# A change to a kernel

A Trainium2 kernel in raw Bass for eight cores. Each change is traced through the code before it is run; then its result is given, and at the end why.

## The inputs

From the reference program:

~~~python
kernel_name = 'mk_recurrent_d1_jaxref_1024_a2216e'
def setup_inputs(seed: int = 0):
    np.random.seed(seed)
    _w = jnp.asarray
    def _L0_attn_setup():
        import jax, jax.numpy as jnp
        import numpy as np
        import math
        from functools import partial
        N_HEAD = 16
        CHUNK = 64
        key = jax.random.key(seed)
        ks = jax.random.split(key, 5)
        B, T, D = (4, 4096, 1024)
        s = 0.02
        return {'x': jax.random.normal(ks[0], (B, T, D), jnp.float32), 'Wq': jax.random.normal(ks[1], (D, D), jnp.float32) * s, 'Wk': jax.random.normal(ks[2], (D, D), jnp.float32) * s, 'Wv': jax.random.normal(ks[3], (D, D), jnp.float32) * s, 'Wo': jax.random.normal(ks[4], (D, D), jnp.float32) * s, 'alpha_raw': jnp.zeros((1, N_HEAD, 1, 1), jnp.float32), 'beta_raw': jnp.zeros((1, N_HEAD, 1, 1), jnp.float32)}
    _L0_attn_in = _L0_attn_setup()
    def _L0_ffn_setup():
        import math
        import jax, jax.numpy as jnp
        import numpy as np
        B, T, D = (4, 4096, 1024)
        H = 16
        HD = D // H
        CAP = int(4096 * 0.125)
        DFF = int(D * 4 * 2 / 3)
        EPS = 1e-06
        def rmsnorm(x, g):
            return x * jax.lax.rsqrt(jnp.mean(x * x, axis=-1, keepdims=True) + EPS) * g
        key = jax.random.key(seed)
        ks = jax.random.split(key, 9)
        s = lambda k, shape: jax.random.normal(k, shape, jnp.float32) * 0.02
        return {'x': jax.random.normal(ks[0], (B, T, D), jnp.float32), 'w_router': s(ks[1], (D,)), 'W_qkv': s(ks[2], (3 * D, D)), 'W_out': s(ks[3], (D, D)), 'g1': jnp.ones((D,), jnp.float32), 'g2': jnp.ones((D,), jnp.float32), 'W1': s(ks[4], (DFF, D)), 'W2': s(ks[5], (DFF, D)), 'W3': s(ks[6], (D, DFF))}
    _L0_ffn_in = _L0_ffn_setup()
    _d = {
        "L0_attn_x": _L0_attn_in["x"],
        "L0_attn_Wq": _L0_attn_in["Wq"],
        "L0_attn_Wk": _L0_attn_in["Wk"],
        "L0_attn_Wv": _L0_attn_in["Wv"],
        "L0_attn_Wo": _L0_attn_in["Wo"],
        "L0_attn_alpha_raw": _L0_attn_in["alpha_raw"],
        "L0_attn_beta_raw": _L0_attn_in["beta_raw"],
        "L0_ffn_w_router": _L0_ffn_in["w_router"],
        "L0_ffn_W_qkv": _L0_ffn_in["W_qkv"],
        "L0_ffn_W_out": _L0_ffn_in["W_out"],
        "L0_ffn_g1": _L0_ffn_in["g1"],
        "L0_ffn_g2": _L0_ffn_in["g2"],
        "L0_ffn_W1": _L0_ffn_in["W1"],
        "L0_ffn_W2": _L0_ffn_in["W2"],
        "L0_ffn_W3": _L0_ffn_in["W3"],
    }
    _x0 = _d["L0_attn_x"]
    _d["L0_attn_x"] = jax.random.normal(jax.random.fold_in(jax.random.key(seed), 1), (16, 2048, 1024), dtype=_x0.dtype)
    del _x0
    return _d
~~~

## The kernel

This version passes the check below. Parts that the changes do not touch are left out, as marked.

~~~python
from contextlib import ExitStack
import numpy as np
import concourse.bass as bass
import concourse.mybir as mybir
from concourse.bass_utils import run_bass_kernel_spmd
from concourse.bass_core_rust import IndirectOffsetOnAxis
F32 = mybir.dt.float32
BF16 = mybir.dt.bfloat16
I32 = mybir.dt.int32
U8 = mybir.dt.uint8
AF = mybir.ActivationFunctionType
ALU = mybir.AluOpType
AX = mybir.AxisListType
NEG = -1e30
DTSZ = {F32: 4, BF16: 2, I32: 4}
class Arena:
    def __init__(self, ap, nbytes):
        self.ap = ap
        self.nbytes = nbytes
        self.off = 0
    def mark(self):
        return self.off
    def reset(self, mark=0):
        self.off = mark
    def al(self, shape, dtype):
        sz = DTSZ[dtype]
        free = 1
        for d in shape[1:]:
            free *= d
        nb = free * sz
        off = (self.off + 127) & ~127
        assert off + nb <= self.nbytes, f"arena overflow: need {nb} at {off}, cap {self.nbytes}"
        self.off = off + nb
        v = self.ap[:, off:off + nb].bitcast(dtype)
        if len(shape) == 3:
            v = v.rearrange("p (a b) -> p a b", a=shape[1])
        elif len(shape) == 4:
            v = v.rearrange("p (a b c) -> p a b c", a=shape[1], b=shape[2])
        if shape[0] < 128:
            v = v[0:shape[0]]
        return v
class Signals:
    def __init__(self, sem):
        self.sem = sem
        self.n = dict.fromkeys(sem, 0)
        self.at = {}
    def restart(self):
        self.n = dict.fromkeys(self.sem, 0)
    def up(self, name, inst, by=1):
        inst.then_inc(self.sem[name], by)
        self.n[name] += by
    def mark(self, label, name):
        self.at[label] = (self.sem[name], self.n[name])
    def of(self, *label):
        return self.at.get(label, (None, 0))
class Counting:
    def __getattr__(self, name):
        return self._call
    def _call(self, *args, **kw):
        return self
SEMS = {
# ... lines 62 to 70 left out
def build_program(cfg):
    T = cfg["T"]
    R = cfg["R"]
    D = 1024
    H = 16
    DH = 64
    C = 64
    NCH = T // C
    NT = T // 128
    CAP = T // 4
    NCAP = CAP // 128
    DFFP = cfg["DFFP"]
    KFF = DFFP // 128
    NF = 4 * (H // 2)
    SLABS = 5
    GROUPS = NCH // 4 + 1
    NP = H // 2
    LV = 6
    WIN = 8
    nc = bass.Bass("TRN2", target_bir_lowering=False, detect_race_conditions=True)
    def ext(name, shape, dt=F32):
        return nc.dram_tensor(name, shape, dt, kind="ExternalInput").ap()
    def internal(name, shape, dt=F32):
        return nc.dram_tensor(name, shape, dt, kind="Internal").ap()
# ... lines 95 to 112 left out
    y_out = nc.dram_tensor("y", [R, T, D], F32, kind="ExternalOutput").ap()
# ... lines 114 to 124 left out
    def sbf(n, s, d=F32):
        return ctx.enter_context(nc.sbuf_tensor(n, s, d))
    with ctx:
# ... lines 128 to 148 left out
        fine_sb = sbf("fine_sb", [128, NT])
        cnt_sb = sbf("cnt_sb", [128, 3, NT])
        rki32 = [sbf(f"rki32_{i}", [128, NT], I32) for i in range(R)]
        idx_sb = [sbf(f"idx_sb{i}", [128, NCAP], I32) for i in range(R)]
        prs_sb = sbf("prs_sb", [128, NCAP, 8])
        pbn_sb = sbf("pbn_sb", [128, NCAP, 2, 6])
        pmv_sb = sbf("pmv_sb", [128, NCAP, 2])
        fst_sb = sbf("fst_sb", [128, NCAP, 4])
        fmax_sb = [sbf(f"fmax_sb{i}", [128, 2]) for i in range(4)]
        fsum_sb = [sbf(f"fsum_sb{i}", [128, 2]) for i in range(4)]
        frec_sb = [sbf(f"frec_sb{i}", [128, 2]) for i in range(4)]
        ARENA_KB = 186
        AR = sbf("AR", [128, ARENA_KB * 1024], U8)
        ar = Arena(AR[:], ARENA_KB * 1024)
        wk_sb = ar.al([128, 8, D], BF16)
        wv_sb = ar.al([128, 8, D], BF16)
        wq_sb = ar.al([128, 8, D], BF16)
        wo_sb = ar.al([128, 8, D], BF16)
        base = ar.mark()
        xnT = [ar.al([128, 8, 512], BF16) for _ in range(3)]
        qT_sb = [ar.al([128, NP, 512], BF16) for _ in range(2)]
        ksq_sb = ar.al([128, NP, C], F32)
        kss_sb = ar.al([128, NP], F32)
        krn_sb = ar.al([128, NP], F32)
        kn_sb = [ar.al([128, NP, C], BF16) for _ in range(2)]
        ka_sb = [ar.al([128, NP, C], BF16) for _ in range(2)]
        kT_sb = [ar.al([128, NP, C], BF16) for _ in range(2)]
        NL_sb = [[ar.al([128, 2, NP, C], BF16) for _ in range(2)] for _ in range(2)]
        U_sb = [ar.al([128, NP, C], BF16) for _ in range(2)]
        v_sb = [ar.al([128, NP, C], BF16) for _ in range(2)]
        vb_sb = [ar.al([128, NP, C], BF16) for _ in range(2)]
        W_sb = ar.al([128, NP, C], BF16)
        Mt_sb = ar.al([128, NP, C], BF16)
        Mn_sb = ar.al([128, NP, C], BF16)
        sm_sb = ar.al([128, NP, C], F32)
        smax_sb = ar.al([128, NP], F32)
        ssum_sb = ar.al([128, NP], F32)
        srec_sb = ar.al([128, NP], F32)
        attn_sb = ar.al([128, NP, C], BF16)
        attnT_sb = ar.al([128, NP, C], BF16)
        coT_sb = [ar.al([128, NP, 128], BF16) for _ in range(2)]
        st_sb = [ar.al([128, D], BF16) for _ in range(2)]
        beside = ar.mark()
        x_t = [ar.al([128, D], F32) for _ in range(4)]
        xnb_t = [ar.al([128, D], BF16) for _ in range(2)]
        prod_t = [ar.al([128, D], BF16) for _ in range(2)]
        diag_t = [ar.al([128, 128], F32) for _ in range(4)]
        sbcast = ar.al([128, T], F32)
        cmp_t = [ar.al([128, T], BF16) for _ in range(2)]
        tie_t = [ar.al([128, 128], BF16) for _ in range(2)]
        ar.reset(beside)
        xe_t = [ar.al([128, D], F32) for _ in range(4)]
        g_t = [ar.al([128, D], F32) for _ in range(4)]
        se_t = [ar.al([128, D], BF16) for _ in range(4)]
        ar.reset(base)
        xsel_sb = ar.al([128, NCAP, D], F32)
        mk_z = ar.mark()
        z_sb = ar.al([128, NCAP, D], F32)
        mk_h = ar.mark()
        h_sb = ar.al([128, NCAP, D], BF16)
        hT_sb = ar.al([128, 8, CAP], BF16)
        mk_wA = ar.mark()
        wA_sb = ar.al([128, 8, D], BF16)
        mk_wB = ar.mark()
        wB_sb = ar.al([128, 8, D], BF16)
        mk_qk = ar.mark()
        qkT_sb = ar.al([128, 16, CAP], BF16)
        ET_sb = [ar.al([128, 2, NCAP, 128], BF16) for _ in range(3)]
        mk_oT = ar.mark()
        oT_sb = ar.al([128, 8, CAP], BF16)
        w12_sb = [ar.al([128, 8, 256], BF16) for _ in range(3)]
# ... lines 220 to 236 left out
        pbW = [ctx.enter_context(nc.psum_tensor(f"pbW{i}", [128, 1024], F32)) for i in range(4)]
        pb = [pbW[i // 2][:, (i % 2) * 512:(i % 2) * 512 + 512] for i in range(8)]
        sem = {n: ctx.enter_context(nc.semaphore("s_" + n)) for ns in SEMS.values() for n in ns}
        sig = Signals(sem)
        of = sig.of
        def barrier(e, who, *key):
            for n in SEMS[who]:
                sig.mark((*key, n), n)
            for n in sem:
                s, value = of(*key, n)
                if value > 0:
                    e.wait_ge(s, value)
        def rows(j):
            return slice(j * 128, (j + 1) * 128)
        def cols(t):
            return slice(t * 512, (t + 1) * 512)
        def half(i):
            return slice(64 * i, 64 * i + 64)
        def toks(n):
            return slice(n * C, n * C + C)
        def blk(bank):
            return bank.rearrange("p (h c) -> p h c", h=NP)
        def over(cols8):
            return cols8.unsqueeze(2).to_broadcast([128, NP, C])
        U_B, S_B = pb[0], pb[1]
        N_B, L_B, NL_B = pb[2], pb[3], pbW[1]
        KB, VB, GB, AB = pb[4], pb[5], pb[6], pb[7]
        def ahead_of(n):
            return (2 * (n - 8), 2 * (n - 8) + 1) if 8 <= n < 16 else ()
        def group(k):
            first = [(0, 2 * k), (0, 2 * k + 1)] if k < NCH // 4 else []
            return first + ([(1, 2 * k - 2), (1, 2 * k - 1)] if k else [])
        SPREAD = (10, 12, 14, 16)
        def selected_at(r, n):
            if r:
                return []
            return {25: [(0, 0)], 26: [(0, 1)], 27: [(0, 2)], 28: [(0, 3)], 31: [(1, 0), (1, 1)]}.get(n, [])
        def load(e, name, out, in_, *label):
            sig.up(name, e.dma_start(out=out, in_=in_), 16)
            sig.mark(label, name)
        def load_x(e, r, j):
            load(e, f"x{j % 4}", x_t[j % 4][:], x_in[r, rows(j), :], "x", r, j)
        def store_xnb(e, r, j):
            e.wait_ge(*of("xnb", r, j))
            load(e, f"xb{j % 2}", xnb_dram[r, rows(j), :], xnb_t[j % 2][:], "xnb stored", r, j)
        def load_window(e, r, w):
            for j in range(4 * w, 4 * w + 4):
                e.wait_ge(*of("xnb stored", r, j))
            if w >= 3:
                e.wait_ge(*of("vproj mm", r, WIN * (w - 2) - 1))
            for kt in range(8):
                sig.up(f"w{w}", e.dma_start(out=xnT[w % 3][:, kt, :], in_=xnb_dram[r, cols(w), rows(kt)],
                                            transpose=True), 16)
            sig.mark(("xnT", r, w), f"w{w}")
        def store_s(e, r, m):
            e.wait_ge(*of("s", r, m, 1))
            load(e, f"st{m % 2}", s_dram[r, rows(m), :], st_sb[m % 2][:], "s stored", r, m)
        def store_selected(e, r, qb):
            e.wait_ge(*of("p h", r, qb))
            load(e, f"xs{qb}", xsel_dram[r, rows(qb), :], x_t[qb][:], "xsel stored", r, qb)
            load(e, f"hs{qb % 2}", hb_dram[r, rows(qb), :], xnb_t[qb % 2][:], "h stored", r, qb)
        def load_index(e, r):
            e.wait_ge(*of("index", r))
            sig.up(f"ix{r}", e.dma_start(out=idx_sb[r][:], in_=idx_dram[r].rearrange("(n p) o -> p (n o)", p=128),
                                         allow_slow_non_contiguous=True), 16)
            sig.mark(("idx", r), f"ix{r}")
        def load_last(e, k):
            for t, (r, m) in enumerate(group(k)):
                if k:
                    store_y(e, k - 1, t) if t == 3 else None
                    if t < len(group(k - 1)):
                        e.wait_ge(*of("y", k - 1, t))
                e.wait_ge(*of("s stored", r, m))
                load(e, f"ex{t}", xe_t[t][:], x_in[r, rows(m), :], "ex", k, t)
                load(e, f"es{t}", se_t[t][:], s_dram[r, rows(m), :], "es", k, t)
        def store_y(e, k, t):
            if t < len(group(k)):
                r, m = group(k)[t]
                e.wait_ge(*of("out", k, t))
                load(e, f"ey{t}", y_out[r, rows(m), :], xe_t[t][:], "y", k, t)
        def ff_slab(e, r, o):
            if o >= SLABS:
                e.wait_ge(*of("w2 mm", r, o - SLABS))
            load(e, f"wf{o % SLABS}", w12_sb[o % SLABS][:], w12b_dram[o], "w12", r, o)
        def ff_begin(e, r):
# ... lines 322 to 326 left out
            for kt in range(8):
                sig.up("hT", e.dma_start(out=hT_sb[:, kt, :], in_=hb_dram[r, :, rows(kt)], transpose=True), 16)
            sig.mark(("f hT", r), "hT")
            if r:
                e.wait_ge(*of("w3 mm", r - 1, 0, NCAP - 1))
# ... lines 332 to 340 left out
        def store_gp(e, r, qb):
            e.wait_ge(*of("silu p", r, qb))
            load(e, "gp", gp_dram[r][rows(qb), :], z_sb[:, qb, :], "gp stored", r)
# ... lines 344 to 435 left out
        def po_done(inst, *label):
            sig.up("po", inst)
            sig.mark(label, "po")
        def scale_kv(e, r, n):
            e.wait_ge(*of("kn", r, n))
            if n >= 2:
                e.wait_ge(*of("W mm", r, n - 2))
            po_done(e.tensor_tensor(ka_sb[n % 2][:], kn_sb[n % 2][:], over(na_sb[:]), ALU.mult), "ka", r, n)
            e.wait_ge(*of("v", r, n))
            if n >= 2:
                e.wait_ge(*of("state mm", r, n - 2))
            po_done(e.tensor_tensor(vb_sb[n % 2][:], v_sb[n % 2][:], over(nb_sb[:]), ALU.mult), "vb", r, n)
        def scale_attn(e, r, n):
            e.wait_ge(*of("s rec", r, n))
            if n:
                e.wait_ge(*of("attnT mm", r, n - 1))
            po_done(e.tensor_tensor(attn_sb[:], sm_sb[:], over(srec_sb[:]), ALU.mult), "attn", r, n)
        def scale_E(e, r, j):
            w = 128 * (j % 4 + 1)
            e.wait_ge(*of("f rec", r, j))
            po_done(e.tensor_tensor(E_sb[j % 4][:, :, 0:w], E_sb[j % 4][:, :, 0:w],
                                    frec_sb[j % 4][:].unsqueeze(2).to_broadcast([128, 2, w]), ALU.mult), "E", r, j)
        def cast_weights(e, piece):
            if piece < 8:
                out, in_ = wqkvb_dram[rows(piece), :], wqkvT_d[rows(piece), :]
            elif piece == 8:
                out, in_ = woutb_dram, woutT_d
            elif piece < 9 + KFF:
                out, in_ = w12b_dram[piece - 9], w12_d[piece - 9]
            else:
                part = slice(256 * (piece - 9 - KFF), 256 * (piece - 8 - KFF))
                out, in_ = w3b_dram[part, :], w3T_d[part, :]
            sig.up("pc", e.dma_start(out=out, in_=in_), 16)
        def scatter_tokens(e, r, j, last):
            e.wait_ge(*of("ranks", r))
            sig.up("sc", e.indirect_dma_start(
                out=idx_dram[r], out_offset=IndirectOffsetOnAxis(rki32[r][:, j:j + 1], 0),
                in_=tok_sb[r][:, j:j + 1], in_offset=None, bounds_check=last, oob_is_err=False), 16)
            sig.mark(("index", r), "sc")
        def gather_rows(e, r, last):
            e.wait_ge(*of("idx", r))
            for qb in range(NCAP):
# ... lines 478 to 482 left out
                sig.up(f"xg{r}", e.indirect_dma_start(
                    out=x_t[qb][:], out_offset=None, in_=x_in.rearrange("r t d -> (r t) d"),
                    in_offset=IndirectOffsetOnAxis(idx_sb[r][:, qb:qb + 1], 0),
                    bounds_check=last, oob_is_err=False), 16)
            sig.mark(("xr", r), f"xg{r}")
        def gather_gate(e, k, t, last):
            r, m = group(k)[t]
            e.wait_ge(*of("g", k, t))
            sig.up(f"ga{t}", e.indirect_dma_start(
                out=g_t[t][:], out_offset=None, in_=gp_dram[r],
                in_offset=IndirectOffsetOnAxis(rki32[r][:, m:m + 1], 0), bounds_check=last, oob_is_err=False), 16)
            sig.mark(("ga", k, t), f"ga{t}")
        def gpsimd_program(e):
            last = e.alloc_register("last_selected")
# ... lines 497 to 499 left out
            for name, w, d in (("wk", wk_sb, wqkvT3_d[1]), ("wv", wv_sb, wqkvT3_d[2]),
                               ("wq", wq_sb, wqkvT3_d[0]), ("wo", wo_sb, woT_d)):
                sig.up(name, e.dma_start(out=w[:], in_=d.rearrange("(k p) o -> p k o", p=128)), 16)
                sig.mark((name,), name)
            pieces = 9 + KFF + DFFP // 256
            scale_kv(e, 0, 0)
# ... lines 506 to 538 left out
        def ac_done(inst, *label):
            sig.up("ac", inst)
            sig.mark(label, "ac")
        def ac_copy(e, label, out, in_, *waits):
            for w in waits:
                e.wait_ge(*of(*w))
            ac_done(e.activation(out, in_, AF.Copy), *label)
        def inverse_root(e, key, out, tmp, in_, *label):
            e.wait_ge(*of(key, *label))
            ac_done(e.activation(tmp, in_, AF.Ln), key, "ln", *label)
            e.wait_ge(*of(key, "ln", *label))
            ac_done(e.activation(out, tmp, AF.Exp, scale=-0.5), key, "root", *label)
        def ln_rstd(e, r, j):
            c = slice(j, j + 1)
            inverse_root(e, "var", rstd_sb[r][:, c], fine_sb[:, c], ve_sb[r][:, c], r, j)
        def ln_rows(e, r, j):
            c = slice(j, j + 1)
            e.wait_ge(*of("nmr", r, j))
            if j >= 2:
                e.wait_ge(*of("xnb stored", r, j - 2))
            elif r:
                e.wait_ge(*of("xnb stored", 0, NT - 2 + j))
            ac_done(e.activation(xnb_t[j % 2][:], x_t[j % 4][:], AF.Identity, bias=nmr_sb[r][:, c],
                                 scale=rstd_sb[r][:, c]), "xnb", r, j)
        def ac_chunks_begin(e, r):
            square_k(e, r, 0)
            invert_norm(e, r, 0)
            copy_v(e, r, 0)
            copy_kT(e, r, 0)
        def square_k(e, r, n):
            e.wait_ge(*of("kproj mm", r, n))
            if n:
                e.wait_ge(*of("k ss", r, n - 1))
            ac_done(e.activation(ksq_sb[:], blk(KB), AF.Square), "k square", r, n)
        def invert_norm(e, r, n):
            inverse_root(e, "k norm2", krn_sb[:], krn_sb[:], kss_sb[:], r, n)
        def copy_v(e, r, n):
            ac_copy(e, ("v", r, n), v_sb[n % 2][:], blk(VB), ("vproj mm", r, n))
        def copy_kT(e, r, n):
            ac_copy(e, ("kT", r, n), kT_sb[n % 2][:], blk(GB), ("kT mm", r, n))
        def copy_s(e, r, m, nn):
            if m >= 2:
                e.wait_ge(*of("s stored", r, m - 2))
            ac_copy(e, ("s", r, m, nn), st_sb[m % 2][:, cols(nn)], VB, ("wo mm", r, m, nn))
        def copy_NL(e, r, n, li):
            out = NL_sb[n % 2][(li + 1) % 2]
            if li < 4:
                ac_copy(e, ("NL", r, n, li), out[:].rearrange("p a h c -> p (a h c)"), NL_B[:, :], ("NL mm", r, n, li))
            else:
                ac_copy(e, ("NL", r, n, li), out[:, 1, :, :], blk(L_B), ("NL mm", r, n, li))
        def copy_co(e, r, n):
            ac_copy(e, ("co", r, n), coT_sb[(n // 2) % 2][:, :, half(n % 2)], blk(VB), ("out mm", r, n))
        def ac_chunk(e, r, n):
            ahead = n + 1 < NCH
            tiles = ahead_of(n) if r == 0 else ()
            before = ahead_of(n - 1) if r == 0 and n else ()
            if n >= 3:
                copy_s(e, r, (n - 3) // 2, (n - 1) % 2)
            copy_NL(e, r, n, 0)
            if n:
                ac_copy(e, ("W", r, n - 1), W_sb[:], blk(GB), ("W mm", r, n - 1))
                copy_co(e, r, n - 1)
            if before:
                ln_rstd(e, 1, before[1])
            copy_NL(e, r, n, 1)
            if ahead:
                square_k(e, r, n + 1)
            copy_NL(e, r, n, 2)
            if ahead:
                invert_norm(e, r, n + 1)
            if n:
                ac_copy(e, ("Mn", r, n), Mn_sb[:], blk(GB), ("Mn mm", r, n))
            if tiles:
                ln_rstd(e, 1, tiles[0])
            for b, qb in selected_at(r, n):
                inverse_root(e, "p var", prs_sb[:, qb, 2:3], prs_sb[:, qb, 1:2], prs_sb[:, qb, 0:1], b, qb)
            copy_NL(e, r, n, 3)
            if ahead:
                copy_kT(e, r, n + 1)
            e.wait_ge(*of("s sub", r, n))
            ac_done(e.activation(sm_sb[:], sm_sb[:], AF.Exp, scale=0.125), "exp", r, n)
            if ahead:
                copy_v(e, r, n + 1)
            copy_NL(e, r, n, 4)
            if tiles:
                ln_rows(e, 1, tiles[0])
            for b, qb in selected_at(r, n):
                inverse_root(e, "p mean", prs_sb[:, qb, 5:6], prs_sb[:, qb, 4:5], prs_sb[:, qb, 3:4], b, qb)
            if r == 0 and n in SPREAD:
                q = SPREAD.index(n)
                if q == 0:
                    e.wait_ge(*of("counts", 0, NT - 1))
                ac_copy(e, ("sbcast", 1, q), sbcast[:, cols(q)], AB, ("spread", 1, q))
            if before:
                ln_rows(e, 1, before[1])
            if n:
                e.wait_ge(*of("out mm", r, n - 1))
            ac_copy(e, ("attnT", r, n), attnT_sb[:], blk(AB), ("attnT mm", r, n))
        def ac_chunks_end(e, r):
            copy_s(e, r, NT - 2, 1)
            copy_co(e, r, NCH - 1)
            for nn in range(2):
                copy_s(e, r, NT - 1, nn)
        def last_gate(e, k):
            for t, (r, m) in enumerate(group(k)):
                e.wait_ge(*of("ex", k, t))
                if k and t < len(group(k - 1)):
                    e.wait_ge(*of("out", k - 1, t))
                ac_done(e.activation(g_t[t][:], xe_t[t][:], AF.Silu, bias=nmr_sb[r][:, m:m + 1],
                                     scale=rstd_sb[r][:, m:m + 1]), "g", k, t)
        def ac_feed_forward(e, r):
            def copy_qk(hp, a):
                e.wait_ge(*of("f qk mm", r, hp, a))
                ac_done(e.activation(qkT_sb[:, 8 * a + hp, :], pb[0], AF.Copy, scale=1.0 if a else 0.125),
                        "f qk", r, hp, a)
            for a in range(2):
                copy_qk(0, a)
            for j in range(NF + 3):
                if j < NF:
# ... lines 658 to 663 left out
                    for i in range(2):
                        ac_done(e.activation(E_sb[j % 4][:, i, 0:w], pbW[1 + j % 2][:, 512 * i:512 * i + w], AF.Exp,
                                             bias=fmax_sb[j % 4][:, i:i + 1], accum_out=fsum_sb[j % 4][:, i:i + 1]),
                                "f exp", r, j)
                    if j % 4 < 2 and j // 4 + 1 < NP:
                        copy_qk(j // 4 + 1, j % 4)
                if j >= 3 and (j - 3) % 4 == 3:
                    hp = (j - 3) // 4
                    ac_copy(e, ("oT", r, hp), oT_sb[:, hp, :], pb[1], ("oT mm", r, hp))
            for qb in range(NCAP):
                e.wait_ge(*of("z", r, qb, 1))
                ac_done(e.activation(h_sb[:, qb, :], z_sb[:, qb, :], AF.Square, accum_out=fst_sb[:, qb, 0:1]),
                        "f sq", r, qb)
                inverse_root(e, "f mean", fst_sb[:, qb, 3:4], fst_sb[:, qb, 2:3], fst_sb[:, qb, 1:2], r, qb)
                ac_copy(e, ("f2 hT", r, qb), hT_sb[:, :, rows(qb)], tr_bank(qb), ("f2 mm", r, qb))
            for o in range(KFF):
                e.wait_ge(*of("w1 mm", r, o))
                if o >= 2:
                    e.wait_ge(*of("gT", r, o - 2))
                ac_done(e.activation(su_sb[o % 2][:], pb[2 * (o % 2)], AF.Silu), "silu", r, o)
            for qb in range(NCAP):
                e.wait_ge(*of("xp", r, 1, qb))
# ... lines 686 to 713 left out
        def dv_done(inst, *label):
            sig.up("dv", inst)
            sig.mark(label, "dv")
        def statistics(e, bn, mv, ve, x, key, *label):
            for h in range(2):
                dv_done(e.bn_stats(bn[:, h, :], x[:, cols(h)]), key, "bn", *label)
            e.wait_ge(*of(key, "bn", *label))
            dv_done(e.bn_aggr(mv, bn.rearrange("p a b -> p (a b)")), key, "mv", *label)
            e.wait_ge(*of(key, "mv", *label))
            dv_done(e.tensor_scalar(ve, mv[:, 1:2], 1e-5, None, ALU.add), key, *label)
        def ln_stats(e, r, j):
            e.wait_ge(*of("x", r, j))
            statistics(e, bn_sb[:, j % 2, :, :], mv_sb[r][:, j, :], ve_sb[r][:, j:j + 1], x_t[j % 4], "var", r, j)
        def ln_score(e, r, j):
            if j >= 2:
                e.wait_ge(*of("score", r, j - 2))
            elif r:
                e.wait_ge(*of("score", 0, NT - 1))
            dv_done(e.scalar_tensor_tensor(prod_t[j % 2][:], x_t[j % 4][:], mv_sb[r][:, j, 0:1], wrb_sb[:],
                                           ALU.subtract, ALU.mult, accum_out=sc_sb[r][:, j:j + 1]), "score", r, j)
        def ln_shift(e, r, j):
            e.wait_ge(*of("var", "root", r, j))
            dv_done(e.tensor_scalar(nmr_sb[r][:, j:j + 1], mv_sb[r][:, j, 0:1], rstd_sb[r][:, j:j + 1], -1.0,
                                    ALU.mult, ALU.mult), "nmr", r, j)
        def score_quarter(e, r, q):
# ... lines 739 to 744 left out
            e.wait_ge(*of("fine 1", r, q))
            dv_done(e.tensor_scalar(f, f, -0.5, 1.5, ALU.mult, ALU.add), "fine 2", r, q)
            e.wait_ge(*of("fine 2", r, q))
            dv_done(e.tensor_tensor(f, f, rstd_sb[r][:, c], ALU.mult), "fine 3", r, q)
# ... lines 749 to 758 left out
        def count_before(e, r, j):
# ... lines 760 to 765 left out
            if j:
                dv_done(e.tensor_scalar(cmp_t[j % 2][:, 0:128 * j], sbcast[:, 0:128 * j], mine, 0.0, ALU.is_ge, ALU.add,
                                        accum_out=cnt_sb[:, 0, j:j + 1]), "counts before", r, j)
            else:
                dv_done(e.memset(cnt_sb[:, 0, 0:1], 0.0), "counts before", r, j)
            dv_done(e.scalar_tensor_tensor(tie_t[j % 2][:], sbcast[:, rows(j)], mine, lowtri_sb[:], ALU.is_equal,
                                           ALU.mult, accum_out=cnt_sb[:, 2, j:j + 1]), "counts tie", r, j)
        def count_after(e, r, j):
            dv_done(e.tensor_scalar(cmp_t[j % 2][:, 128 * j:T], sbcast[:, 128 * j:T], sc_sb[r][:, j:j + 1], 0.0,
                                    ALU.is_gt, ALU.add, accum_out=cnt_sb[:, 1, j:j + 1]), "counts", r, j)
        def ranks(e, r):
            e.wait_ge(*of("counts", r, NT - 1))
            dv_done(e.tensor_tensor(fine2_sb[:], cnt_sb[:, 0, :], cnt_sb[:, 1, :], ALU.add), "rank 0", r)
            e.wait_ge(*of("rank 0", r))
            dv_done(e.tensor_tensor(fine2_sb[:], fine2_sb[:], cnt_sb[:, 2, :], ALU.add), "rank 1", r)
            e.wait_ge(*of("rank 1", r))
            dv_done(e.tensor_copy(rki32[r][:], fine2_sb[:]), "ranks", r)
        def select_stats(e, r, qb):
            e.wait_ge(*of("xr", r))
            statistics(e, pbn_sb[:, qb, :, :], pmv_sb[:, qb, :], prs_sb[:, qb, 0:1], x_t[qb], "p var", r, qb)
        def select_mean(e, r, qb):
            e.wait_ge(*of("p var", "root", r, qb))
            dv_done(e.tensor_scalar(prs_sb[:, qb, 6:7], pmv_sb[:, qb, 1:2], prs_sb[:, qb, 2:3], prs_sb[:, qb, 2:3],
                                    ALU.mult, ALU.mult), "p square", r, qb)
            e.wait_ge(*of("p square", r, qb))
            dv_done(e.tensor_scalar(prs_sb[:, qb, 3:4], prs_sb[:, qb, 6:7], 1e-6, None, ALU.add), "p mean", r, qb)
        def select_rows(e, r, qb):
            dv_done(e.tensor_scalar(x_t[qb][:], x_t[qb][:], pmv_sb[:, qb, 0:1], prs_sb[:, qb, 2:3],
                                    ALU.subtract, ALU.mult), "p xsel", r, qb)
            e.wait_ge(*of("p mean", "root", r, qb))
            e.wait_ge(*of("p xsel", r, qb))
            if qb >= 2:
                e.wait_ge(*of("h stored", r, qb - 2))
            elif r:
                e.wait_ge(*of("h stored", 0, qb + 2))
            else:
                e.wait_ge(*of("xnb stored", 1, NT - 2 + qb))
            dv_done(e.scalar_tensor_tensor(xnb_t[qb % 2][:], x_t[qb][:], prs_sb[:, qb, 5:6], g12_sb[:, 0, :],
                                           ALU.mult, ALU.mult), "p h", r, qb)
        def sum_k(e, r, n):
            e.wait_ge(*of("k square", r, n))
            dv_done(e.tensor_reduce(kss_sb[:], ksq_sb[:], axis=AX.X, op=ALU.add), "k ss", r, n)
            e.wait_ge(*of("k ss", r, n))
            dv_done(e.tensor_scalar(kss_sb[:], kss_sb[:], 1e-24, 65536.0, ALU.max, ALU.mult), "k norm2", r, n)
        def norm_k(e, r, n):
            e.wait_ge(*of("k norm2", "root", r, n))
            dv_done(e.scalar_tensor_tensor(kn_sb[n % 2][:], blk(KB), 256.0, over(krn_sb[:]), ALU.mult, ALU.mult),
                    "kn", r, n)
        def mask_G(e, r, n):
            e.wait_ge(*of("G mm", r, n))
            dv_done(e.tensor_tensor(NL_sb[n % 2][0][:].rearrange("p a h c -> p a (h c)"),
                                    GB.unsqueeze(1).to_broadcast([128, 2, 512]),
                                    mNL_sb[:].rearrange("p a h c -> p a (h c)"), ALU.mult), "NL", r, n, -1)
        def copy_q(e, r, w, hp):
            e.wait_ge(*of("q mm", r, w, hp))
            dv_done(e.tensor_copy(qT_sb[w % 2][:, hp, :], KB), "q", r, w, hp)
        def add_U(e, r, n, li):
            before = U_sb[n % 2] if li else kn_sb[n % 2]
            e.wait_ge(*of("U mm", r, n, li))
            dv_done(e.tensor_tensor(U_sb[n % 2][:], blk(U_B), before[:], ALU.add), "U", r, n, li)
        def dv_chunks_begin(e, r):
            sum_k(e, r, 0)
            norm_k(e, r, 0)
            for hp in range(NP):
                copy_q(e, r, 0, hp)
            mask_G(e, r, 0)
        def beside_early(e, n):
            if n and ahead_of(n - 1):
                ln_shift(e, 1, ahead_of(n - 1)[1])
            if n in SPREAD:
                score_quarter(e, 1, SPREAD.index(n))
            if n < 8:
                count_before(e, 0, 2 * n)
                count_after(e, 0, 2 * n)
            if ahead_of(n):
                ln_stats(e, 1, ahead_of(n)[0])
                ln_score(e, 1, ahead_of(n)[0])
            if 17 <= n < 25:
                count_before(e, 1, 2 * (n - 17))
                count_after(e, 1, 2 * (n - 17))
            for b, qb in selected_at(0, n):
                select_stats(e, b, qb)
        def beside_middle(e, n):
            if ahead_of(n):
                ln_shift(e, 1, ahead_of(n)[0])
            for b, qb in selected_at(0, n):
                select_mean(e, b, qb)
# ... lines 853 to 868 left out
        def gate_s(e, k, t):
            e.wait_ge(*of("ga", k, t))
            e.wait_ge(*of("es", k, t))
            dv_done(e.tensor_tensor(g_t[t][:], se_t[t][:], g_t[t][:], ALU.mult), "sg", k, t)
        def add_x(e, k, t):
            e.wait_ge(*of("sg", k, t))
            dv_done(e.tensor_tensor(xe_t[t][:], xe_t[t][:], g_t[t][:], ALU.add), "out", k, t)
        def last_at(n, place):
            k, t = n // 4 - 1, {(0, "late"): 0, (1, "early"): 1, (1, "late"): 2, (2, "early"): 3}.get((n % 4, place), 4)
            return [(k, t)] if k >= 0 and t < len(group(k)) else []
        def dv_chunk(e, r, n):
            ahead = n + 1 < NCH
            add_U(e, r, n, 0)
            if r == 0:
                beside_early(e, n)
            for k, t in last_at(n, "early") if r else ():
                gate_s(e, k, t)
                add_x(e, k, t)
            add_U(e, r, n, 1)
            if n:
                e.wait_ge(*of("state mm", r, n - 1))
                dv_done(e.tensor_copy(Mt_sb[:], blk(S_B)), "Mt", r, n)
            if ahead:
                sum_k(e, r, n + 1)
            add_U(e, r, n, 2)
            e.wait_ge(*of("S mm", r, n))
            dv_done(e.tensor_reduce(smax_sb[:], blk(AB), axis=AX.X, op=ALU.max), "s max", r, n)
            if ahead:
                norm_k(e, r, n + 1)
            e.wait_ge(*of("s max", r, n))
            if n:
                e.wait_ge(*of("attn", r, n - 1))
            dv_done(e.tensor_tensor(sm_sb[:], blk(AB), over(smax_sb[:]), ALU.subtract), "s sub", r, n)
            add_U(e, r, n, 3)
            if r == 0:
                beside_middle(e, n)
            add_U(e, r, n, 4)
            e.wait_ge(*of("exp", r, n))
            dv_done(e.tensor_reduce(ssum_sb[:], sm_sb[:], axis=AX.X, op=ALU.add), "s sum", r, n)
            e.wait_ge(*of("s sum", r, n))
            dv_done(e.reciprocal(srec_sb[:], ssum_sb[:]), "s rec", r, n)
# ... lines 910 to 914 left out
            if r == 0:
                beside_late(e, n)
            for k, t in last_at(n, "late") if r else ():
                gate_s(e, k, t)
                add_x(e, k, t)
        def dv_feed_forward(e, r):
            if r:
                e.wait_ge(*of("gp stored", r - 1))
            for qb in range(NCAP):
                for nn in range(2):
                    e.wait_ge(*of("f v mm", r, qb, nn))
                    dv_done(e.tensor_copy(vn_sb[:, qb, cols(nn)], pb[2 + (2 * qb + nn) % 4]), "f v", r, qb, nn)
            for j in range(NF + 3):
                if j < NF:
# ... lines 929 to 932 left out
                    dv_done(e.tensor_reduce(fmax_sb[j % 4][:],
                                            pbW[1 + j % 2][:].rearrange("p (i c) -> p i c", i=2)[:, :, 0:w],
                                            axis=AX.X, op=ALU.max, negate=True), "f max", r, j)
                if 1 <= j <= NF:
                    e.wait_ge(*of("f exp", r, j - 1))
# ... lines 938 to 948 left out
            for qb in range(NCAP):
                for nn in range(2):
                    e.wait_ge(*of("wout mm", r, qb, nn))
                    dv_done(e.tensor_tensor(z_sb[:, qb, cols(nn)], pb[2 + nn], xsel_sb[:, qb, cols(nn)], ALU.add),
                            "z", r, qb, nn)
                e.wait_ge(*of("f sq", r, qb))
                dv_done(e.tensor_scalar(fst_sb[:, qb, 1:2], fst_sb[:, qb, 0:1], 1.0 / D, 1e-6, ALU.mult, ALU.add),
                        "f mean", r, qb)
                e.wait_ge(*of("f mean", "root", r, qb))
                dv_done(e.scalar_tensor_tensor(h_sb[:, qb, :], z_sb[:, qb, :], fst_sb[:, qb, 3:4], g12_sb[:, 1, :],
                                               ALU.mult, ALU.mult), "f2 h", r, qb)
            for o in range(KFF):
                e.wait_ge(*of("w2 mm", r, o))
                e.wait_ge(*of("silu", r, o))
                dv_done(e.tensor_tensor(gT_sb[:, o, :], pb[2 * (o % 2) + 1], su_sb[o % 2][:], ALU.mult), "gT", r, o)
            for nn in range(2):
                for qb in range(NCAP):
                    e.wait_ge(*of("w3 mm", r, nn, qb))
                    dv_done(e.tensor_tensor(z_sb[:, qb, cols(nn)], pb[4 + qb], z_sb[:, qb, cols(nn)], ALU.add),
                            "xp", r, nn, qb)
        def vector_program(e):
# ... lines 970 to 981 left out
            for q in range(T // 512):
                score_quarter(e, 0, q)
            dv_chunks_begin(e, 0)
            for n in range(NCH):
                dv_chunk(e, 0, n)
            for qb in (2, 3):
                select_stats(e, 1, qb)
                select_mean(e, 1, qb)
                select_rows(e, 1, qb)
            barrier(e, "vector", "feed forward")
            dv_feed_forward(e, 0)
            dv_feed_forward(e, 1)
            barrier(e, "vector", "second")
            dv_chunks_begin(e, 1)
            for n in range(NCH):
                dv_chunk(e, 1, n)
            for k in (GROUPS - 2, GROUPS - 1):
                for t in range(len(group(k))):
                    gate_s(e, k, t)
                    add_x(e, k, t)
            barrier(e, "vector", "end")
        def pe_done(inst, *label):
            sig.up("pe", inst)
            sig.mark(label, "pe")
        def products(e, out, lhsT, rhs, first):
            for hp in range(NP):
                for i in range(2):
                    inst = e.matmul(out[half(i), hp, :], lhsT[half(i), hp, :], rhs[half(i), hp, :],
                                    start=first and hp == 0, stop=True, skip_group_check=True,
                                    tile_position=(64 * i, 64 * i))
            return inst
        def transposes(e, out, in_):
            for hp in range(NP):
                for i in range(2):
                    inst = e.matmul(out[half(i), hp, :], in_[half(i), hp, :], id_bf[half(i), half(i)],
                                    start=hp == 0, stop=True, skip_group_check=True,
                                    tile_position=(64 * i, 64 * i))
            return inst
        def by_token(e, bank, n, w, part):
            for kt in range(4 * part, 4 * part + 4):
                for i in range(2):
                    inst = e.matmul(bank[half(i), :], xnT[(n // WIN) % 3][:, kt, toks(n % WIN)], w[:, kt, cols(i)],
                                    start=kt == 0, stop=kt == 7, skip_group_check=True,
                                    tile_position=(0, 64 * i))
            return inst
        def kproj(e, r, n, part):
            if part == 0:
                e.wait_ge(*of("wk"))
                e.wait_ge(*of("xnT", r, n // WIN))
                if n >= 2 and (n - 2) // WIN + 1 < NCH // WIN:
                    e.wait_ge(*of("q", r, (n - 2) // WIN + 1, (n - 2) % WIN))
            inst = by_token(e, KB, n, wk_sb, part)
            if part:
                pe_done(inst, "kproj mm", r, n)
        def vproj(e, r, n, part):
            if part == 0:
                e.wait_ge(*of("wv"))
                if n >= 2:
                    e.wait_ge(*of("co", r, n - 2))
            inst = by_token(e, VB, n, wv_sb, part)
            if part:
                pe_done(inst, "vproj mm", r, n)
        def qproj(e, r, w, hp):
            e.wait_ge(*of("wq"))
            e.wait_ge(*of("xnT", r, w))
            e.wait_ge(*of("kn", r, max(0, (w - 1) * WIN + hp + 1)))
            if w == 0 and hp:
                e.wait_ge(*of("q", r, w, hp - 1))
            for kt in range(8):
                inst = e.matmul(KB, wq_sb[:, kt, rows(hp)], xnT[w % 3][:, kt, :], start=kt == 0, stop=kt == 7)
            pe_done(inst, "q mm", r, w, hp)
        def k_transposed(e, r, n):
            e.wait_ge(*of("kn", r, n))
            if n >= 2:
                e.wait_ge(*of("Mn", r, n - 1))
            pe_done(transposes(e, blk(GB), kn_sb[n % 2]), "kT mm", r, n)
        def gram(e, r, n):
            e.wait_ge(*of("kT", r, n))
            pe_done(products(e, blk(GB), kT_sb[n % 2], kT_sb[n % 2], True), "G mm", r, n)
        def level(e, r, n, li):
            N, L = [NL_sb[n % 2][li % 2][:, i, :, :] for i in range(2)]
            e.wait_ge(*of("NL", r, n, li - 1))
            if li < 4:
                products(e, blk(N_B), L, N, True)
            if li < 5:
                pe_done(products(e, blk(L_B), N, L, True), "NL mm", r, n, li)
            if li:
                e.wait_ge(*of("U", r, n, li - 1))
            elif n:
                e.wait_ge(*of("U", r, n - 1, LV - 1))
            pe_done(products(e, blk(U_B), L, U_sb[n % 2] if li else kn_sb[n % 2], True), "U mm", r, n, li)
        def state(e, r, n):
            e.wait_ge(*of("vb", r, n))
            inst = products(e, blk(S_B), U_sb[n % 2], vb_sb[n % 2], n == 0)
            if n:
                e.wait_ge(*of("W", r, n))
                e.wait_ge(*of("Mt", r, n))
                inst = products(e, blk(S_B), W_sb, Mt_sb, False)
            pe_done(inst, "state mm", r, n)
        def state_transposed(e, r, n):
            e.wait_ge(*of("Mt", r, n))
            e.wait_ge(*of("W", r, n - 1))
            pe_done(transposes(e, blk(GB), Mt_sb), "Mn mm", r, n)
        def scores(e, r, n):
            if n:
                e.wait_ge(*of("attnT", r, n - 1))
            e.wait_ge(*of("q", r, n // WIN, NP - 1))
            e.matmul(AB, id_bf[:], smask_sb[:], start=True, stop=False, skip_group_check=True)
            q = qT_sb[(n // WIN) % 2][:, :, toks(n % WIN)]
            pe_done(products(e, blk(AB), q, kT_sb[n % 2], False), "S mm", r, n)
        def attn_transposed(e, r, n):
            e.wait_ge(*of("attn", r, n))
            if r == 0 and n in SPREAD:
                e.wait_ge(*of("sbcast", 1, SPREAD.index(n)))
            pe_done(transposes(e, blk(AB), attn_sb), "attnT mm", r, n)
        def forget(e, r, n):
            e.wait_ge(*of("U", r, n, LV - 1))
            e.wait_ge(*of("ka", r, n))
            pe_done(products(e, blk(GB), ka_sb[n % 2], U_sb[n % 2], True), "W mm", r, n)
        def outputs(e, r, n):
            if n >= 2:
                e.wait_ge(*of("s", r, (n - 2) // 2, n % 2))
            if n:
                e.wait_ge(*of("Mn", r, n))
                products(e, blk(VB), Mn_sb, qT_sb[(n // WIN) % 2][:, :, toks(n % WIN)], True)
            e.wait_ge(*of("attnT", r, n))
            pe_done(products(e, blk(VB), v_sb[n % 2], attnT_sb, n == 0), "out mm", r, n)
        def project_out(e, r, m, nn):
            n = 2 * m + 2 + nn
            e.wait_ge(*of("wo"))
            e.wait_ge(*of("co", r, min(n, NCH) - 1))
            if n + 1 < NCH:
                e.wait_ge(*of("v", r, n + 1))
            elif n > NCH:
                e.wait_ge(*of("s", r, m, 0))
            for kt in range(8):
                inst = e.matmul(VB, coT_sb[m % 2][:, kt, :], wo_sb[:, kt, cols(nn)], start=kt == 0, stop=kt == 7)
            pe_done(inst, "wo mm", r, m, nn)
        def spread(e, r, q, bank):
            e.wait_ge(*of("diag", r, q))
            for i in range(4):
                inst = e.matmul(bank[:, rows(i)], ones_sb[:], diag_t[i][:], start=True, stop=True, skip_group_check=True)
            pe_done(inst, "spread", r, q)
        def pe_chunks_begin(e, r):
            for part in range(2):
                kproj(e, r, 0, part)
            for part in range(2):
                vproj(e, r, 0, part)
            for hp in range(NP):
                qproj(e, r, 0, hp)
            k_transposed(e, r, 0)
            gram(e, r, 0)
        def pe_chunk(e, r, n):
# ... lines 1135 to 1144 left out
            if n:
                state(e, r, n - 1)
            level(e, r, n, 2)
            scores(e, r, n)
# ... lines 1149 to 1156 left out
            level(e, r, n, 4)
            if r == 0 and n in SPREAD:
                spread(e, 1, SPREAD.index(n), AB)
            if ahead:
# ... lines 1161 to 1167 left out
        def pe_chunks_end(e, r):
            outputs(e, r, NCH - 1)
            for nn in range(2):
                project_out(e, r, NT - 1, nn)
        def tr_bank(qb):
            return pb[6 + qb % 2].bitcast(BF16).rearrange("p (k c) -> p k c", k=8)
        def tr4_bank(j):
            return pb[6 + j % 2].bitcast(BF16).rearrange("p (i k c) -> p i k c", i=2, k=4)
# ... lines 1176 to 1189 left out
        def f_qk(e, r, hp, a):
            w = wA_sb if hp // 4 else wB_sb
            e.wait_ge(*of("f wqk", r, hp // 4))
            if a:
                e.wait_ge(*of("f qk", r, hp, 0))
            elif hp:
                e.wait_ge(*of("f qk", r, hp - 1, 1))
            for kt in range(8):
                inst = e.matmul(pb[0], w[:, kt, 512 * a + 128 * (hp % 4):512 * a + 128 * (hp % 4 + 1)], hT_sb[:, kt, :],
                                start=kt == 0, stop=kt == 7)
            pe_done(inst, "f qk mm", r, hp, a)
# ... lines 1201 to 1216 left out
        def f_turn(e, r, j):
            e.wait_ge(*of("E", r, j))
            if j >= 2:
                e.wait_ge(*of("ET", r, j - 2))
            elif r:
                e.wait_ge(*of("xp", r - 1, 1, NCAP - 1))
            for i in range(2):
                for kb in range(j % 4 + 1):
                    inst = e.transpose(tr4_bank(j)[:, i, kb, :], E_sb[j % 4][:, i, rows(kb)], id_bf[:])
            pe_done(inst, "ET mm", r, j)
# ... lines 1227 to 1239 left out
        def f_turn_h(e, r, qb):
            e.wait_ge(*of("f2 h", r, qb))
            if qb >= 2:
                e.wait_ge(*of("f2 hT", r, qb - 2))
            for kt in range(8):
                inst = e.transpose(tr_bank(qb)[:, kt, :], h_sb[:, qb, rows(kt)], id_bf[:])
            pe_done(inst, "f2 mm", r, qb)
# ... lines 1247 to 1326 left out
def make_consts(T, CAP):
    import ml_dtypes
    C = 64
# ... lines 1330 to 1336 left out
    tri = np.ascontiguousarray(np.tile(tri, (2, 1, 1)))
    smask = np.where(t_i[None, :] > t_i[:, None], NEG, 0.0).astype(ml_dtypes.bfloat16)
    smask = np.ascontiguousarray(np.tile(smask, (2, 8)))
# ... lines 1340 to 1343 left out
def make_inputs_map(cfg, xshard, Wq, Wk, Wv, Wo, alpha_raw, beta_raw, w_router,
                    W_qkv, W_out, g1, g2, W1, W2, W3):
    T, R, DFFP = cfg["T"], cfg["R"], cfg["DFFP"]
    CAP = T // 4
    D = 1024
    tr = lambda w: np.ascontiguousarray(np.asarray(w, np.float32).T)
    DFF = W1.shape[0]
# ... lines 1351 to 1368 left out
_CFG = dict(T=2048, R=2, DFFP=2816)
_N_CORES = 8
_BUILT = None
def _get_program():
    global _BUILT
    if _BUILT is None:
        _BUILT = build_program(_CFG)
    return _BUILT
# ... lines 1377 to 1393 left out
~~~

## The check

Each version is built for the chip and then run in the instruction-level simulator with its race detector on. The run must end, and the outputs must be finite and agree with the reference within bounds. A version can fail by a data race, a semaphore race, a deadlock, NaN or inf, wrong values, a read of memory that it has not written, or a refusal by the build. The simulator fills memory that was never written with NaN and refuses most reads of bytes that still belong to an earlier tile. The race detector takes semaphore waits and drains, with what follows from them, as order. Queue order serves between TensorE's matmuls and transposes, except in the row-tile case below; on another engine it does not order a compute instruction's write after an earlier compute instruction's read, whatever the distance. It also counts as data races, when nothing orders them, two engines on one PSUM bank and 32-partition quadrant, reads included; two matmuls from different row tiles of one tiling mode into one bank and quadrant; and two Pool instructions in which different Q7 cores both read or both write the same 16 partitions, the cores being counted from each operand's start partition. A wait on an engine's compute instruction covers its earlier compute instructions. Most reads of SBUF or PSUM bytes last written under another tensor's name are refused, padding included.

## Change 1, to the kernel above

~~~diff
--- before.py
+++ after.py
@@ -170,11 +170,10 @@
         ksq_sb = ar.al([128, NP, C], F32)
         kss_sb = ar.al([128, NP], F32)
         krn_sb = ar.al([128, NP], F32)
-        kn_sb = [ar.al([128, NP, C], BF16) for _ in range(2)]
         ka_sb = [ar.al([128, NP, C], BF16) for _ in range(2)]
         kT_sb = [ar.al([128, NP, C], BF16) for _ in range(2)]
-        NL_sb = [[ar.al([128, 2, NP, C], BF16) for _ in range(2)] for _ in range(2)]
-        U_sb = [ar.al([128, NP, C], BF16) for _ in range(2)]
+        NUL_sb = [[ar.al([128, 3, NP, C], BF16) for _ in range(2)] for _ in range(2)]
+        kn_sb = U_sb = [NUL_sb[i][0][:, 1, :, :] for i in range(2)]
         v_sb = [ar.al([128, NP, C], BF16) for _ in range(2)]
         vb_sb = [ar.al([128, NP, C], BF16) for _ in range(2)]
         W_sb = ar.al([128, NP, C], BF16)
@@ -258,8 +257,8 @@
             return bank.rearrange("p (h c) -> p h c", h=NP)
         def over(cols8):
             return cols8.unsqueeze(2).to_broadcast([128, NP, C])
-        U_B, S_B = pb[0], pb[1]
-        N_B, L_B, NL_B = pb[2], pb[3], pbW[1]
+        NU_B = pbW[0][:].rearrange("p (h a c) -> p h a c", h=NP, a=2)
+        L_B, S_B = pb[2], pb[3]
         KB, VB, GB, AB = pb[4], pb[5], pb[6], pb[7]
         def ahead_of(n):
             return (2 * (n - 8), 2 * (n - 8) + 1) if 8 <= n < 16 else ()
@@ -581,11 +580,11 @@
                 e.wait_ge(*of("s stored", r, m - 2))
             ac_copy(e, ("s", r, m, nn), st_sb[m % 2][:, cols(nn)], VB, ("wo mm", r, m, nn))
         def copy_NL(e, r, n, li):
-            out = NL_sb[n % 2][(li + 1) % 2]
+            out = NUL_sb[n % 2][(li + 1) % 2]
+            ac_copy(e, ("L", r, n, li), out[:, 2, :, :], blk(L_B), ("L mm", r, n, li))
             if li < 4:
-                ac_copy(e, ("NL", r, n, li), out[:].rearrange("p a h c -> p (a h c)"), NL_B[:, :], ("NL mm", r, n, li))
-            else:
-                ac_copy(e, ("NL", r, n, li), out[:, 1, :, :], blk(L_B), ("NL mm", r, n, li))
+                ac_copy(e, ("N", r, n, li), out[:, 0, :, :], NU_B[:, :, 0, :], ("U mm", r, n, li))
+            sig.mark(("NL", r, n, li), "ac")
         def copy_co(e, r, n):
             ac_copy(e, ("co", r, n), coT_sb[(n // 2) % 2][:, :, half(n % 2)], blk(VB), ("out mm", r, n))
         def ac_chunk(e, r, n):
@@ -809,20 +808,26 @@
             dv_done(e.tensor_scalar(kss_sb[:], kss_sb[:], 1e-24, 65536.0, ALU.max, ALU.mult), "k norm2", r, n)
         def norm_k(e, r, n):
             e.wait_ge(*of("k norm2", "root", r, n))
+            if n >= 2:
+                e.wait_ge(*of("state mm", r, n - 2))
             dv_done(e.scalar_tensor_tensor(kn_sb[n % 2][:], blk(KB), 256.0, over(krn_sb[:]), ALU.mult, ALU.mult),
                     "kn", r, n)
         def mask_G(e, r, n):
             e.wait_ge(*of("G mm", r, n))
-            dv_done(e.tensor_tensor(NL_sb[n % 2][0][:].rearrange("p a h c -> p a (h c)"),
+            dv_done(e.tensor_tensor(NUL_sb[n % 2][0][:, 0:3:2, :, :].rearrange("p a h c -> p a (h c)"),
                                     GB.unsqueeze(1).to_broadcast([128, 2, 512]),
                                     mNL_sb[:].rearrange("p a h c -> p a (h c)"), ALU.mult), "NL", r, n, -1)
         def copy_q(e, r, w, hp):
             e.wait_ge(*of("q mm", r, w, hp))
             dv_done(e.tensor_copy(qT_sb[w % 2][:, hp, :], KB), "q", r, w, hp)
         def add_U(e, r, n, li):
-            before = U_sb[n % 2] if li else kn_sb[n % 2]
+            before, after = [NUL_sb[n % 2][(li + k) % 2][:, 1, :, :] for k in range(2)]
             e.wait_ge(*of("U mm", r, n, li))
-            dv_done(e.tensor_tensor(U_sb[n % 2][:], blk(U_B), before[:], ALU.add), "U", r, n, li)
+            if li == 1:
+                e.wait_ge(*of("ka", r, n))
+            if li < 4:
+                e.wait_ge(*of("N", r, n, li))
+            dv_done(e.tensor_tensor(after, NU_B[:, :, 1, :], before, ALU.add), "U", r, n, li)
         def dv_chunks_begin(e, r):
             sum_k(e, r, 0)
             norm_k(e, r, 0)
@@ -1003,11 +1008,11 @@
         def pe_done(inst, *label):
             sig.up("pe", inst)
             sig.mark(label, "pe")
-        def products(e, out, lhsT, rhs, first):
+        def products(e, out, lhsT, rhs, first, starts=(0,)):
             for hp in range(NP):
                 for i in range(2):
-                    inst = e.matmul(out[half(i), hp, :], lhsT[half(i), hp, :], rhs[half(i), hp, :],
-                                    start=first and hp == 0, stop=True, skip_group_check=True,
+                    inst = e.matmul(out[half(i), hp], lhsT[half(i), hp, :], rhs[half(i), hp],
+                                    start=first and hp in starts, stop=True, skip_group_check=True,
                                     tile_position=(64 * i, 64 * i))
             return inst
         def transposes(e, out, in_):
@@ -1059,17 +1064,20 @@
             e.wait_ge(*of("kT", r, n))
             pe_done(products(e, blk(GB), kT_sb[n % 2], kT_sb[n % 2], True), "G mm", r, n)
         def level(e, r, n, li):
-            N, L = [NL_sb[n % 2][li % 2][:, i, :, :] for i in range(2)]
+            tile = NUL_sb[n % 2][li % 2]
+            N, U, L = [tile[:, a, :, :] for a in range(3)]
             e.wait_ge(*of("NL", r, n, li - 1))
-            if li < 4:
-                products(e, blk(N_B), L, N, True)
             if li < 5:
-                pe_done(products(e, blk(L_B), N, L, True), "NL mm", r, n, li)
+                pe_done(products(e, blk(L_B), N, L, True), "L mm", r, n, li)
             if li:
                 e.wait_ge(*of("U", r, n, li - 1))
             elif n:
                 e.wait_ge(*of("U", r, n - 1, LV - 1))
-            pe_done(products(e, blk(U_B), L, U_sb[n % 2] if li else kn_sb[n % 2], True), "U mm", r, n, li)
+            if li < 4:
+                inst = products(e, NU_B, L, tile[:, 0:2, :, :].rearrange("p a h c -> p h a c"), True, (0, 4))
+            else:
+                inst = products(e, NU_B[:, :, 1, :], L, U, True, (0, 4))
+            pe_done(inst, "U mm", r, n, li)
         def state(e, r, n):
             e.wait_ge(*of("vb", r, n))
             inst = products(e, blk(S_B), U_sb[n % 2], vb_sb[n % 2], n == 0)
~~~

### Trace

1. Hunks in order.
 - Arena: `kn_sb`, `U_sb`, `NL_sb` become `NUL_sb[n%2][li%2]`, shape [128,3,8,64] (slots 0=N, 1=U, 2=L). `kn_sb` and `U_sb` both name slot 1 of tile 0.
 - PSUM: `NU_B` is `pbW[0]` (banks 0 and 1); `L_B` is bank 2, `S_B` bank 3.
 - `copy_NL`: ScalarE copies L, then N for li<4, and re-marks "NL".
 - `norm_k`: new wait on "state mm" n-2.
 - `mask_G`: writes slots 0 and 2 through `0:3:2`.
 - `add_U`: ping-pongs tiles; new waits on "ka" (li 1) and "N" (li<4).
 - `products`: `starts` parameter and shorter indexing.
 - `level`: L product first, then N and U together.

2. Space. The old tiles took 2 KiB (kn) + 8 KiB (NL) + 2 KiB (U) = 12 KiB per partition. The new ones take 4 × 3 KiB = 12 KiB. Every size is a multiple of 128, so later offsets do not move.

3. Shapes in `level`. For li<4, rhs is `tile[:, 0:2, :, :].rearrange("p a h c -> p h a c")`; indexing `[half(i), hp]` gives [64,2,64], with partition from dim 0 and an element step of 512 for a. `NU_B[half(i), hp]` is [64,2,64], 128 contiguous fp32 at column 128·hp. hp 0–3 fall in bank 0 and hp 4–7 in bank 1; no output crosses a bank. For li≥4, `NU_B[:, :, 1, :]` indexed by hp gives [64,64], like U. The 3-D callers still get [64,64]. The arithmetic is unchanged: L is lhsT for both N and U, as before.

4. Start flags. Does each bank have its bits cleared? `starts=(0, 4)` sets start at hp 0 (bank 0) and hp 4 (bank 1), once for each half i. The Trainium skill's PSUM page says such a matmul clears the whole bank over the quadrants it writes, not the data. Half 0 covers quadrants 0–1 and half 1 covers 2–3. Matmuls at hp 1–3 and 5–7 find clear bits in their own columns and overwrite. For li 4 and 5 the N columns stay stale, but nothing reads them: `copy_NL` reads N only `if li < 4`.

5. `S_B` accumulates across chunks, since `state` passes `n == 0` as first. Could another start clear it? Among the chunk loop's banks, bank 3 now belongs to `S_B` alone; `L_B` starts clear bank 2 and `NU_B` starts clear 0 and 1. The accumulation survives.

6. Tile trip for one chunk. li 0 reads tile 0: N and L from `mask_G`, U = kn. `add_U` 0 reads tile 0 slot 1 and writes tile 1 slot 1. li 1 writes tile 0, li 2 tile 1, li 3 tile 0, li 4 tile 1, li 5 tile 0. With `LV = 6` the final U is in tile 0 slot 1, exactly `U_sb`, which `state` and `forget` read. N for level 4 comes from the li 3 copy into tile 0 slot 0; L for level 5 from the li 4 copy into tile 1 slot 2. All slots are written before they are read.

7. RAW and WAR on VectorE. Queue order alone does not serve there. `add_U` li reads what `add_U` li-1 wrote and overwrites what it read. It first waits "U mm" li; PE issued that after `wait_ge(*of("U", r, n, li - 1))`. The chain orders both. For li 0 of chunk n, PE waited "U" n-1, 5, which also covers chunk n-2's reads of tile 1.

8. Does li 1 destroy kn too early? Its readers are `k_transposed` and "U mm" 0 on PE, both ahead of "U mm" 1; `add_U` 0, covered by step 7; and Pool's `scale_kv` making ka. The last is closed by `if li == 1: e.wait_ge(*of("ka", r, n))`.

9. `norm_k` n overwrites the final U of n-2 in tile 0 slot 1. Readers are `state` n-2 (covered by the new wait) and `forget` n-2. For n-2≥1, `state` itself waits "W", which follows "W mm". For n-2=0 there is no such wait, so coverage rests on `forget` preceding `state` on PE; those lines of `pe_chunk` are left out, but `state` for n≥1 would never complete with `forget` behind it in the queue, and the schedule is one routine for all n. "W mm" is then an earlier PE instruction. `norm_k` n runs in chunk n-1, after the same chunk's wait on "state mm" n-2 for Mt, so this wait adds no cycle.

10. ScalarE writes. L copy li writes tile (li+1)%2 slot 2, last read by level li-1; "L mm" li is later on PE than "U mm" li-1, so the wait covers both. N copy waits "U mm" li, later still. `mask_G` n overwrites slots last read at level 4 of n-2, well before "G mm" n. Next level's operands wait "NL", now marked at the N copy.

11. Bank conflicts. Banks 0–1: PE "U mm" li, then ScalarE N, then VectorE `add_U` (waits "N"), then PE li+1 (waits "NL" and "U"). At li 4 there is no N wait, but "U mm" 4 came after "NL" 3. Level 0 of the next chunk waits "U" n, 5. Bank 2: the next "L mm" waits "NL", and level 5 waited "NL" 4 before the next chunk's level 0. Bank 3: `Mt` waits "state mm"; the next state waits "Mt". The two row tiles write different halves, hence different quadrants.

12. Deadlock? Middle chunk, n=12. ScalarE N0 needs "U mm" 0, which needs U 11,5; VectorE then runs `add_U` 0, `beside_early`, `add_U` 1 (N1), `sum_k`. ScalarE square_k 13 lies after N1, which needs U 0 only. N2 needs U 1; invert_norm needs "k norm2", issued before `add_U` 2. N3 needs U 2, before "s max". exp needs "s sub", before `add_U` 3, which needs N3, ahead of exp on ScalarE. No ring closes on printed lines. The first chunk has no U predecessor, and the last drops only the ahead work.

13. The new "ka" wait: `scale_kv(e, 0, 0)` is issued before the remaining Pool work, and ka n needs only kn n and "W mm" n-2 itself. The Pool loop is left out. ka comes ahead of the "v" wait inside `scale_kv`. If the loop serves n+1 after attn n, its "s rec" n is finished before chunk n+1's `add_U` 1. No printed line shows a cycle.

14. Legality. `add_U` has one PSUM input and one SBUF input. The strided `NU_B[:, :, 0, :]` read by ScalarE is element-aligned. `mask_G` writes two 512-element runs with a step of 1024 elements. All of these have partition from dim 0.

15. Weighing. No fault is certain. The riskiest new access is the second-level overwrite of kn, closed by the "ka" wait; what remains open is the unprinted Pool order behind it and unprinted uses of the moved banks. The forecast is a pass.

Verdict before the run: it passes the check (chance of passing: 79 in 100).

### Result

The version passed the check. It also gave the right result on a Trainium2 chip.

## Why change 1 passed

A near version failed with a data race:

~~~text
PsumBankConflict: PSUM bank conflict (core 0): DVE READ(pbW0) and the earlier Activation READ(pbW0) both use PSUM bank 0, partitions 0-31, and nothing orders them: the earlier instruction is Activation instruction #60 and engine DVE is only synchronized with Activation instructions through #58.
Prior Instruction I-5128 : ACT Activation out=[dt.bfloat16@AR_set+57984:[[95232, 128], [1, 512]]] in=[dt.float32@pbW0_set:[[1024, 128], [128, 8], [1, 64]], 0, 1, 0] func=ActivationFunctionType.Copy  update:S[s_ac]++1
[cut]
~~~

From that version to this one:

~~~diff
--- before.py
+++ after.py
@@ -826,4 +826,6 @@
             if li == 1:
                 e.wait_ge(*of("ka", r, n))
+            if li < 4:
+                e.wait_ge(*of("N", r, n, li))
             dv_done(e.tensor_tensor(after, NU_B[:, :, 1, :], before, ALU.add), "U", r, n, li)
         def dv_chunks_begin(e, r):
~~~

The change puts N and U for one level into the same two PSUM banks: `NU_B` is `pbW[0]`, and one "U mm" group fills both. Two engines then read those banks after the same signal. ScalarE copies `NU_B[:, :, 0, :]` in `copy_NL`, and VectorE reads `NU_B[:, :, 1, :]` in `add_U`. The columns differ, but the check counts two engines on one bank and quadrant as a race, reads included, and the Trainium skill's PSUM page says a read against a read also collides on the chip.

What orders the pair is `if li < 4: e.wait_ge(*of("N", r, n, li))`, placed before the VectorE add. The near version differs only by these two lines. Its message names a DVE read and an Activation read of `pbW0`, bank 0, partitions 0-31; the Activation input has the shape [128, 8, 64] of the N copy, and DVE was synchronized only through Activation #58 while the copy was #60.

At levels 4 and 5 no N copy is made, so no ScalarE partner exists. After levels 0 to 3 the next write into the banks waits for "NL" (re-marked at the N copy) and for "U", so both readers are done before PE overwrites.

The trace in hindsight. The forecast was right. Step 11 decided it: "PE "U mm" li, then ScalarE N, then VectorE `add_U` (waits "N")" is the order whose removal made the near version race.

Step 14 is false in "two 512-element runs with a step of 1024 elements" only if read as a gap; start to start, slot 0 to slot 2 is 2 × 8 × 64 = 1024, so it stands. Step 2's "later offsets do not move" is false for `ka_sb` and `kT_sb`, which move down 2 KiB because `kn_sb` no longer precedes them; it holds from `v_sb` on, and nothing turns on it. Step 11's "the next state waits "Mt"" does not order bank 3: `state` waits for "Mt" only after its first product into `S_B`. That product is ordered by level 4 of the same chunk, earlier on PE, whose wait on "U" 3 covers the `Mt` copy that VectorE issued before it.

Step 15 ranked the overwrite of kn, closed by the "ka" wait, as the riskiest access; the near version shows that the N wait was needed too. Steps 9, 12, 13 and 15 rested partly on left-out lines of `pe_chunk`, `dv_chunk` and `gpsimd_program`. The pass settles their doubts about deadlock, the `forget` order and unprinted users of the moved banks for the simulator; the chip result was right too.

To carry over. When a change packs two results into shared PSUM banks that different engines then read, check that a wait orders the two reads against each other, and not only each of them after the matmul.
